# A change to a kernel

A Trainium2 kernel in raw Bass. Each change is traced through the code before it is run; then its result is given, and at the end why.

## The inputs

From the reference program:

~~~python
kernel_name = 'mk_gnn_resnorm_d1_gnn_r32_a475a3'
~~~

The reference program's inputs, by name, type and shape:

~~~text
x: float32 [3125, 128]
src: int32 [53125]
dst: int32 [53125]
edge_attr_64: float32 [53125, 64]
L0_gnn_eps: float32 [3]
L0_gnn_edge_W: float32 [3, 64, 128]
L0_gnn_edge_b: float32 [3, 128]
L0_gnn_W1: float32 [3, 128, 128]
L0_gnn_b1: float32 [3, 128]
L0_gnn_bn_g: float32 [3, 128]
L0_gnn_bn_b: float32 [3, 128]
L0_gnn_bn_mean: float32 [3, 128]
L0_gnn_bn_var: float32 [3, 128]
L0_gnn_W2: float32 [3, 128, 128]
L0_gnn_b2: float32 [3, 128]
L0_gnn_ln_g: float32 [128]
L0_gnn_ln_b: float32 [128]
~~~

## The kernel

This version passes the check below.

~~~python
import concourse.bass as bass
from concourse import mybir
from contextlib import ExitStack
NODES, FEAT, EDGE_FEAT, LAYERS, EDGES = 3125, 128, 64, 3, 53125
EPS = 1e-5
P = 128
BANK_COLS = 512
QUAD = 4
SLOTS = 8
MIXED = SLOTS - 1
BLOCK_QUADS = 4
BLOCK_TILES = QUAD * BLOCK_QUADS
BLOCKS_IN_BODY = SLOTS // BLOCK_QUADS
BODY_TILES = QUAD * SLOTS
BODIES = -(-EDGES // (P * BODY_TILES))
EDGE_TILES = BODIES * BODY_TILES
EDGES_PAD = EDGE_TILES * P
QUADS = EDGE_TILES // QUAD
BLOCKS = EDGE_TILES // BLOCK_TILES
NODE_TILE = -(-NODES // BLOCKS)
NODE_TILES = BLOCKS
NODES_PAD = NODE_TILES * NODE_TILE
WINDOW = 64
OVERLAP = BANK_COLS - NODE_TILE
GROUP = BANK_COLS // FEAT
GROUPS = -(-NODE_TILES // GROUP)
GROUP_COLS = GROUP * NODE_TILE
X_PARTS = 3
B2_PARTS = 3
TENSOR_TILES = 2
MIXED_POOL = QUAD - TENSOR_TILES
HOTS = 3 if TENSOR_TILES == 3 else 2
PLACES = {3: [("tile", 0), ("tile", 1), ("tile", 2), ("quad", MIXED)],
          2: [("tile", 0), None, ("tile", 1), ("quad", MIXED)]}[TENSOR_TILES]
USES = [u for u in (("quad", 0), ("quad", 1), ("quad", 2), PLACES[0], ("quad", 3), PLACES[1],
                    ("quad", 4), PLACES[2], ("quad", 5), PLACES[3], ("quad", 6)) if u]
NUSES = len(USES)
E_BANKS = 4
ORDER = [0, 1, 2, 3, 4, 5, 7, 6]
FIRST_ROWS = 2 * TENSOR_TILES * P
VECS = 6
def use(l, i, kind, n):
    return (l * BODIES + i) * NUSES + (USES.index((kind, n)) + 1)
def turn(l, i, k):
    return (l * BODIES + i) * SLOTS + (ORDER.index(k) + 1)
def node(l, t):
    return l * NODE_TILES + t + 1
def build(nc, x, attr, src, src_rows_in, dst, dst_first, edge_w, vecs, w1, w2, b2, ln_g, ln_b, tables, out):
    f32, i32, bf16 = mybir.dt.float32, mybir.dt.int32, mybir.dt.bfloat16
    ALU, ACT, AX = mybir.AluOpType, mybir.ActivationFunctionType, mybir.AxisListType
    NT = NODE_TILE
    with ExitStack() as ctx:
        def sb(name, shape, dt=f32):
            return ctx.enter_context(nc.sbuf_tensor(name, shape, dt))
        def sem(name):
            return ctx.enter_context(nc.semaphore(name))
        x_in = sb("x_in", [NT, NODE_TILES, FEAT])
        x_cur = sb("x_cur", [NT, NODE_TILES, FEAT])
        x_rest = sb("x_rest", [P, NODE_TILES, FEAT])
        result = x_rest[0:NT, :, :]
        x_parts = sb("x_parts", [NT, NODE_TILES, X_PARTS, FEAT], bf16)
        z_sum = sb("z_sum", [P, (NODE_TILES - 1) * NT + BANK_COLS])
        x_eps = sb("x_eps", [NT, 2, FEAT])
        zT = sb("zT", [P, 2, NT])
        hT = sb("hT", [P, 2, NT])
        norm = sb("norm", [NT, 2, FEAT])
        stats = sb("stats", [NT, NODE_TILES, 6])
        mean_var = sb("mean_var", [NT, NODE_TILES, 2])
        std = sb("std", [NT, NODE_TILES])
        rstd = sb("rstd", [NT, NODE_TILES])
        zT_all = z_sum[:, 0:NODES_PAD]
        hT_all = x_rest[:, :, :].rearrange("p t d -> p (t d)")[:, 0:NODES_PAD]
        we = sb("we", [EDGE_FEAT + 1, LAYERS, FEAT])
        w1_all = sb("w1_all", [P, LAYERS, FEAT])
        w1_cur = sb("w1_cur", [P, FEAT])
        w2_all = sb("w2_all", [P, LAYERS, FEAT])
        b2_rows = sb("b2_rows", [B2_PARTS, LAYERS, FEAT])
        b2_rest = sb("b2_rest", [B2_PARTS, LAYERS, FEAT])
        b2_part = sb("b2_part", [B2_PARTS, LAYERS, FEAT], bf16)
        b2_split = sb("b2_split", [B2_PARTS, LAYERS, FEAT], bf16)
        ones_b = sb("ones_b", [B2_PARTS, P], bf16)
        zeros_b = sb("zeros_b", [1, BANK_COLS], bf16)
        vec = sb("vec", [P, LAYERS, VECS])
        bn_std = sb("bn_std", [P, LAYERS])
        bn_scale = sb("bn_scale", [P, LAYERS])
        bn_bias = sb("bn_bias", [P, LAYERS])
        bn_tmp = sb("bn_tmp", [P, LAYERS])
        eps1 = sb("eps1", [P, LAYERS])
        eps_col = sb("eps_col", [P, 1])
        g_rows = sb("g_rows", [P, FEAT])
        b_rows = sb("b_rows", [P, FEAT])
        ident = sb("ident", [P, P])
        attr_t = sb("attr_t", [EDGE_FEAT + 1, BLOCKS_IN_BODY, BLOCK_TILES * P])
        src_t = sb("src_t", [P, BLOCKS_IN_BODY, BLOCK_TILES], i32)
        rows = sb("rows", [P, SLOTS, QUAD, FEAT])
        pre = sb("pre", [P, 4, QUAD * FEAT])
        msg = sb("msg", [P, 4, QUAD * FEAT])
        onehot = sb("onehot", [P, 4, QUAD, WINDOW])
        src_rows = sb("src_rows", [P, (BODIES + 1) * TENSOR_TILES * P], i32)
        src_hot = sb("src_hot", [NT, HOTS, NODE_TILES, P], bf16)
        node_i = sb("node_i", [P, NODE_TILES], i32)
        node_f = sb("node_f", [P, NODE_TILES])
        onehot_all = sb("onehot_all", [P, GROUP_COLS])
        iota_i = sb("iota_i", [P, BANK_COLS], i32)
        iota_f = sb("iota_f", [P, BANK_COLS])
        dst_i = sb("dst_i", [P, EDGE_TILES], i32)
        first_i = sb("first_i", [P, EDGE_TILES], i32)
        dst_f = sb("dst_f", [P, EDGE_TILES])
        first_f = sb("first_f", [P, EDGE_TILES])
        dst_rel = sb("dst_rel", [P, EDGE_TILES])
        base_i = sb("base_i", [P, QUADS], i32)
        col_f = sb("col_f", [P, QUADS])
        col_i = sb("col_i", [P, QUADS], i32)
        ends = sb("ends", [P, 4])
        misfits = sb("misfits", [P, 4])
        misfit = sb("misfit", [P, 1])
        ones = sb("ones", [P, 1])
        flag = sb("flag", [1, 1], i32)
        ps = ctx.enter_context(nc.psum_tensor("ps", [P, 8 * BANK_COLS], f32))
        def bank(b, n=BANK_COLS):
            return ps[:, b * BANK_COLS:b * BANK_COLS + n]
        def e_bank(kind, n):
            return bank(USES.index((kind, n)) % E_BANKS)
        def z_bank(h):
            return bank(E_BANKS + h)
        def zh_cols(h, second):
            return bank(6)[:, second * 256 + h * P:second * 256 + h * P + NT]
        def y_cols(h):
            return ps[0:NT, 7 * BANK_COLS + h * FEAT:7 * BANK_COLS + (h + 1) * FEAT]
        def buffer(k):
            return 3 if k == MIXED else k % 3
        x_loaded = sem("x_loaded")
        edges_loaded = sem("edges_loaded")
        rows_loaded = sem("rows_loaded")
        more_rows_loaded = sem("more_rows_loaded")
        weights_loaded = sem("weights_loaded")
        attr_loaded = [sem(f"attr_loaded{n}") for n in range(BLOCKS_IN_BODY)]
        src_loaded = [sem(f"src_loaded{n}") for n in range(BLOCKS_IN_BODY)]
        ident_zero = sem("ident_zero")
        iota_made = sem("iota_made")
        misfit_ready = sem("misfit_ready")
        misfit_sum = sem("misfit_sum")
        flag_ready = sem("flag_ready")
        eps_ready = sem("eps_ready")
        bn_std_ready = sem("bn_std_ready")
        tables_ready = sem("tables_ready")
        gathered = [sem(f"gathered{n}") for n in range(SLOTS)]
        bank_filled = sem("bank_filled")
        bank_taken = sem("bank_taken")
        hot_ready = sem("hot_ready")
        part_ready = [sem(f"part_ready{n}") for n in range(X_PARTS)]
        rest_ready = sem("rest_ready")
        msg_ready = sem("msg_ready")
        onehot_ready = sem("onehot_ready")
        segment_done = sem("segment_done")
        flushed = sem("flushed")
        w1_ready = sem("w1_ready")
        x_eps_ready = sem("x_eps_ready")
        xT_ready = sem("xT_ready")
        z_ready = sem("z_ready")
        h_ready = sem("h_ready")
        hT_ready = sem("hT_ready")
        y_ready = sem("y_ready")
        stats_ready = sem("stats_ready")
        var_ready = sem("var_ready")
        std_ready = sem("std_ready")
        rstd_ready = sem("rstd_ready")
        norm_ready = sem("norm_ready")
        x_ready = sem("x_ready")
        table_ready = sem("table_ready")
        dve_step = sem("dve_step")
        last_var = sem("last_var")
        last_std = sem("last_std")
        out_ready = sem("out_ready")
        out_stored = sem("out_stored")
        g_filled = sem("g_filled")
        g_taken = sem("g_taken")
        g_msg = sem("g_msg")
        g_hot = sem("g_hot")
        g_used = sem("g_used")
        g_layer = sem("g_layer")
        g_step = sem("g_step")
        waits_passed = {name: sem(f"waits_passed_{name}") for name in ("pool", "act", "dve", "pe")}
        block = ctx.enter_context(nc.Block())
        def wait_alone(eng, name, semaphore, value):
            eng.wait_ge(semaphore, value)
            eng.sem_inc(waits_passed[name], 1)
        def one(array, l):
            return array[:, bass.ds(l, 1), :].rearrange("p a d -> p (a d)")
        def groups():
            return [slice(g * GROUP, min((g + 1) * GROUP, NODE_TILES)) for g in range(GROUPS)]
        @block.sync
        def _(sp):
            sp.dma_start(dst_i[:, :], dst).then_inc(edges_loaded, 16)
            sp.dma_start(first_i[:, :], dst_first).then_inc(edges_loaded, 16)
            sp.dma_start(src_rows[:, 0:FIRST_ROWS], src_rows_in[:, 0:FIRST_ROWS]).then_inc(rows_loaded, 16)
            def load_src(i, n):
                sp.dma_start(src_t[:, n, :], src[bass.ds((i * BLOCKS_IN_BODY + n) * P, P), :]).then_inc(src_loaded[n], 16)
            def load_attr(i, n):
                sp.dma_start(attr_t[0:EDGE_FEAT, n, :],
                             attr[bass.ds((i * BLOCKS_IN_BODY + n) * EDGE_FEAT, EDGE_FEAT), :]).then_inc(attr_loaded[n], 16)
            sp.wait_ge(flag_ready, 1)
            general = sp.value_load(flag[0:1, 0:1])
            with sp.If(general == 0):
                with sp.Fori(0, LAYERS) as l:
                    with sp.Fori(0, BODIES) as i:
                        for n in range(BLOCKS_IN_BODY):
                            sp.wait_ge(bank_taken, use(l, i, "quad", min((n + 1) * BLOCK_QUADS, MIXED) - 1))
                            load_src(i, n)
                            sp.wait_ge(bank_filled, use(l, i, "quad", min((n + 1) * BLOCK_QUADS, MIXED) - 1))
                            load_attr(i, n)
            with sp.Else():
                with sp.Fori(0, LAYERS) as l:
                    with sp.Fori(0, BODIES) as i:
                        for n in range(BLOCKS_IN_BODY):
                            q = l * QUADS + i * SLOTS + (n + 1) * BLOCK_QUADS
                            sp.wait_ge(g_taken, q)
                            load_src(i, n)
                            load_attr(i, n)
            for g, ts in enumerate(groups()):
                sp.wait_ge(out_ready, g + 1)
                sp.dma_start(out[ts.start * NT:ts.stop * NT, :].rearrange("(t p) d -> p t d", p=NT),
                             result[:, ts, :]).then_inc(out_stored, 16)
            sp.wait_ge(out_stored, 16 * GROUPS)
        @block.gpsimd
        def _(pool):
            def gather(source, k, tiles=QUAD):
                for j in range(tiles):
                    c = (k % BLOCK_QUADS) * QUAD + j
                    pool.indirect_dma_start(
                        rows[:, k, j, :], None, source,
                        bass.IndirectOffsetOnAxis(ap=src_t[:, k // BLOCK_QUADS, c:c + 1], axis=0),
                    ).then_inc(gathered[k], 16)
            nc.gpsimd.iota(base_i[:, :], pattern=[[-NT, BLOCKS], [0, BLOCK_QUADS]], base=NT,
                           channel_multiplier=0).then_inc(iota_made, 1)
            nc.gpsimd.iota(iota_i[:, :], pattern=[[1, BANK_COLS]], base=0, channel_multiplier=0).then_inc(iota_made, 1)
            nc.gpsimd.iota(node_i[:, :], pattern=[[NT, NODE_TILES]], base=0, channel_multiplier=1).then_inc(iota_made, 1)
            nc.gpsimd.memset(ident[:, :], 0.0).then_inc(ident_zero, 1)
            pool.wait_ge(ident_zero, 1)
            nc.gpsimd.affine_select(out=ident[:, :], in_=ident[:, :], compare_op=ALU.not_equal, fill=1.0,
                                    base=0, pattern=[[-1, P]], channel_multiplier=1).then_inc(iota_made, 1)
            pool.wait_ge(flag_ready, 1)
            general = pool.value_load(flag[0:1, 0:1])
            for l, source in enumerate([x] + tables):
                with pool.If(general == 0):
                    if l >= 1:
                        pool.wait_ge(table_ready, 16 * NODE_TILES * l)
                    with pool.Fori(0, BODIES) as i:
                        for k in ORDER:
                            if k % BLOCK_QUADS == 0:
                                pool.wait_ge(src_loaded[k // BLOCK_QUADS], (i + (1 + l * BODIES)) * 16)
                            wait_alone(pool, "pool", bank_taken, use(l, i, "quad", k))
                            gather(source, k, MIXED_POOL if k == MIXED else QUAD)
                with pool.Else():
                    if l >= 1:
                        pool.wait_ge(table_ready, 16 * l)
                    with pool.Fori(0, BODIES) as i:
                        for k in range(SLOTS):
                            if k % BLOCK_QUADS == 0:
                                pool.wait_ge(src_loaded[k // BLOCK_QUADS], (i + (1 + l * BODIES)) * 16)
                            wait_alone(pool, "pool", g_taken, i * SLOTS + (l * QUADS + k + 1))
                            gather(source, k)
        @block.scalar
        def _(act):
            act.dma_start(x_in[:, :, :], x[0:NODES_PAD, :].rearrange("(t p) d -> p t d", p=NT)).then_inc(x_loaded, 16)
            for to, of in ((we, edge_w), (vec, vecs), (w1_all, w1), (w2_all, w2), (b2_rows, b2)):
                act.dma_start(to[:, :, :], of).then_inc(weights_loaded, 16)
            for to, of in ((g_rows, ln_g), (b_rows, ln_b)):
                act.dma_start(to[:, :], of).then_inc(weights_loaded, 16)
            act.dma_start(src_rows[:, FIRST_ROWS:], src_rows_in[:, FIRST_ROWS:]).then_inc(more_rows_loaded, 16)
            act.wait_ge(x_loaded, 16)
            nc.scalar.activation(x_cur[:, :, :], x_in[:, :, :], ACT.Copy).then_inc(x_ready, NODE_TILES)
            act.wait_ge(weights_loaded, 16 * 7)
            act.wait_ge(eps_ready, 1)
            nc.scalar.activation(bn_std[:, :], vec[:, :, 4], ACT.Sqrt, bias=eps_col[:, :]).then_inc(bn_std_ready, 1)
            act.wait_ge(tables_ready, 1)
            general = act.value_load(flag[0:1, 0:1])
            def scaled(l, t, h, upto=None):
                nc.scalar.activation(x_eps[:, h, :], one(x_cur, t), ACT.Identity,
                                     scale=eps1[0:NT, bass.ds(l, 1)]).then_inc(x_eps_ready, 1)
            def hidden(l, t, h, upto=None):
                wait_alone(act, "act", h_ready, node(l, upto or t))
                nc.scalar.activation(hT[:, h, :], zh_cols(h, 1), ACT.Relu, scale=bn_scale[:, bass.ds(l, 1)],
                                     bias=bn_bias[:, bass.ds(l, 1)]).then_inc(hT_ready, 1)
            def deviation(l, t, h, upto=None):
                act.wait_ge(var_ready, node(l, t))
                nc.scalar.activation(std[:, h:h + 1], mean_var[:, h, 1:2], ACT.Sqrt,
                                     bias=eps_col[0:NT, :]).then_inc(std_ready, 1)
            def features(l, t, h, upto=None):
                wait_alone(act, "act", norm_ready, node(l, t))
                nc.scalar.activation(one(x_cur, t), norm[:, h, :], ACT.Relu).then_inc(x_ready, 1)
                wait_alone(act, "act", x_ready, node(l, t) + NODE_TILES)
                for n, table in enumerate(tables):
                    with act.If(l == n):
                        act.dma_start(table[bass.ds(t * NT, NT), :], one(x_cur, t)).then_inc(table_ready, 16)
            def message(l, i, k):
                act.wait_ge(bank_taken, use(l, i, "quad", k) + NUSES)
                nc.scalar.activation(msg[:, buffer(k), :], pre[:, buffer(k), :], ACT.Relu).then_inc(msg_ready, 1)
            def body(l, i, nodes):
                t0, t1 = i * 2 - 2, i * 2 - 1
                if nodes:
                    scaled(l, t0, 0)
                message(l, i, 0)
                message(l, i, 1)
                if nodes:
                    hidden(l, t0, 0)
                message(l, i, 2)
                if nodes:
                    deviation(l, t0, 0)
                message(l, i, 3)
                if nodes:
                    scaled(l, t1, 1)
                message(l, i, 4)
                if nodes:
                    features(l, t0, 0)
                    hidden(l, t1, 1)
                message(l, i, 5)
                message(l, i, MIXED)
                if nodes:
                    deviation(l, t1, 1)
                message(l, i, 6)
                if nodes:
                    features(l, t1, 1)
            with act.If(general == 0):
                with act.Fori(0, LAYERS) as l:
                    wait_alone(act, "act", x_ready, (l + 1) * NODE_TILES)
                    nc.scalar.activation(w1_cur[:, :], one(w1_all, l), ACT.Copy).then_inc(w1_ready, 1)
                    nc.scalar.activation(x_parts[:, :, 0, :], x_cur[:, :, :], ACT.Copy).then_inc(part_ready[0], 1)
                    act.wait_ge(rest_ready, l + 1)
                    nc.scalar.activation(x_parts[:, :, 1, :], x_rest[0:NT, :, :], ACT.Copy).then_inc(part_ready[1], 1)
                    body(l, 0, False)
                    with act.Fori(1, BODIES) as i:
                        body(l, i, True)
                    last = ((NODE_TILES - 2, 0), (NODE_TILES - 1, 1))
                    for stage in (scaled, hidden, deviation, features):
                        for t, h in last:
                            stage(l, t, h, NODE_TILES - 1)
            with act.Else():
                with act.Fori(0, LAYERS) as l:
                    wait_alone(act, "act", x_ready, (l + 1) * NODE_TILES)
                    nc.scalar.activation(result, x_cur[:, :, :], ACT.Identity,
                                         scale=eps1[0:NT, bass.ds(l, 1)]).then_inc(x_eps_ready, 1)
                    with act.Fori(0, BODIES) as i:
                        for k in range(SLOTS):
                            act.wait_ge(g_taken, l * QUADS + i * SLOTS + (SLOTS + k + 1))
                            nc.scalar.activation(msg[:, k % 2, :], pre[:, k % 2, :], ACT.Relu).then_inc(g_msg, 1)
                    step = l * 6
                    wait_alone(act, "act", g_layer, l + 1)
                    nc.scalar.activation(w1_cur[:, :], one(w1_all, l), ACT.Copy).then_inc(w1_ready, 1)
                    for g, ts in enumerate(groups()):
                        n = (ts.stop - ts.start) * NT
                        ins = nc.scalar.activation(zT_all[:, g * GROUP_COLS:g * GROUP_COLS + n], bank(g, n), ACT.Copy)
                    ins.then_inc(g_step, 1)
                    wait_alone(act, "act", g_step, step + 2)
                    for g, ts in enumerate(groups()):
                        n = (ts.stop - ts.start) * NT
                        ins = nc.scalar.activation(hT_all[:, g * GROUP_COLS:g * GROUP_COLS + n], bank(g, n), ACT.Relu,
                                                   scale=bn_scale[:, bass.ds(l, 1)], bias=bn_bias[:, bass.ds(l, 1)])
                    ins.then_inc(g_step, 1)
                    act.wait_ge(var_ready, l + 1)
                    nc.scalar.activation(std[:, :], mean_var[:, :, 1], ACT.Sqrt, bias=eps_col[0:NT, :]).then_inc(std_ready, 1)
                    act.wait_ge(g_step, step + 5)
                    nc.scalar.activation(x_cur[:, :, :], result, ACT.Relu).then_inc(x_ready, NODE_TILES)
                    wait_alone(act, "act", x_ready, (l + 2) * NODE_TILES)
                    for n, table in enumerate(tables):
                        with act.If(l == n):
                            act.dma_start(table.rearrange("(t p) d -> p t d", p=NT), x_cur[:, :, :]
                                          ).then_inc(table_ready, 16)
                    act.sem_inc(g_step, 1)
            for g, ts in enumerate(groups()):
                act.wait_ge(last_var, g + 1)
                nc.scalar.activation(std[:, ts], mean_var[:, ts, 1], ACT.Sqrt, bias=eps_col[0:NT, :]).then_inc(last_std, 1)
        @block.vector
        def _(dve):
            done = [0]
            def step(ins):
                done[0] += 1
                ins.then_inc(dve_step, 1)
                dve.wait_ge(dve_step, done[0])
            nc.vector.memset(eps_col[:, :], EPS).then_inc(eps_ready, 1)
            nc.vector.memset(attr_t[EDGE_FEAT:EDGE_FEAT + 1, :, :], 1.0)
            nc.vector.memset(ones[:, :], 1.0)
            nc.vector.memset(zeros_b[:, :], 0.0)
            nc.vector.memset(b2_split[:, :, :], 0.0)
            step(nc.vector.memset(ones_b[:, :], 1.0))
            for semaphore, value in ((bank_filled, NUSES), (bank_taken, NUSES), (flushed, 2),
                                     (g_filled, SLOTS), (g_taken, SLOTS), (g_used, 1)):
                dve.sem_inc(semaphore, value)
            dve.wait_ge(edges_loaded, 32)
            dve.wait_ge(iota_made, 4)
            nc.vector.tensor_copy(dst_f[:, :], dst_i[:, :])
            step(nc.vector.tensor_copy(first_f[:, :], first_i[:, :]))
            nc.vector.tensor_tensor(dst_rel[:, :], dst_f[:, :], first_f[:, :], ALU.subtract)
            step(nc.vector.tensor_tensor(col_f[:, :], first_f[:, 0:EDGE_TILES:QUAD], base_i[:, :], ALU.add))
            nc.vector.tensor_reduce(ends[:, 0:1], dst_rel[:, :], AX.X, ALU.max)
            nc.vector.tensor_reduce(ends[:, 1:2], dst_rel[:, :], AX.X, ALU.min)
            nc.vector.tensor_reduce(ends[:, 2:3], col_f[:, :], AX.X, ALU.max)
            step(nc.vector.tensor_reduce(ends[:, 3:4], col_f[:, :], AX.X, ALU.min))
            nc.vector.tensor_scalar(misfits[:, 0:1], ends[:, 0:1], float(WINDOW), None, ALU.is_ge)
            nc.vector.tensor_scalar(misfits[:, 1:2], ends[:, 1:2], 0.0, None, ALU.is_lt)
            nc.vector.tensor_scalar(misfits[:, 2:3], ends[:, 2:3], float(BANK_COLS - WINDOW), None, ALU.is_gt)
            step(nc.vector.tensor_scalar(misfits[:, 3:4], ends[:, 3:4], 0.0, None, ALU.is_lt))
            nc.vector.tensor_reduce(misfit[:, :], misfits[:, :], AX.X, ALU.add).then_inc(misfit_ready, 1)
            step(nc.vector.tensor_copy(col_i[:, :], col_f[:, :]))
            dve.wait_ge(misfit_sum, 1)
            nc.vector.tensor_copy(flag[:, :], ps[0:1, 0:1]).then_inc(flag_ready, 1)
            step(nc.vector.tensor_copy(iota_f[:, :], iota_i[:, :]))
            step(nc.vector.tensor_copy(node_f[:, :], node_i[:, :]))
            dve.wait_ge(weights_loaded, 16 * 7)
            dve.wait_ge(bn_std_ready, 1)
            step(nc.vector.reciprocal(bn_tmp[:, :], bn_std[:, :]))
            step(nc.vector.tensor_tensor(bn_scale[:, :], bn_tmp[:, :], vec[:, :, 1], ALU.mult))
            step(nc.vector.tensor_tensor(bn_tmp[:, :], vec[:, :, 0], vec[:, :, 3], ALU.subtract))
            step(nc.vector.tensor_tensor(bn_bias[:, :], bn_tmp[:, :], bn_scale[:, :], ALU.mult))
            step(nc.vector.tensor_tensor(bn_bias[:, :], bn_bias[:, :], vec[:, :, 2], ALU.add))
            step(nc.vector.tensor_scalar(eps1[:, :], vec[:, :, 5], 1.0, None, ALU.add))
            for n in range(B2_PARTS):
                left = b2_rows if n == 0 else b2_rest
                step(nc.vector.tensor_copy(b2_part[:, :, :], left[:, :, :]))
                step(nc.vector.scalar_tensor_tensor(b2_split[:, :, :], b2_part[:, :, :], ident[0:B2_PARTS, n:n + 1],
                                                    b2_split[:, :, :], ALU.mult, ALU.add))
                step(nc.vector.tensor_tensor(b2_rest[:, :, :], left[:, :, :], b2_part[:, :, :], ALU.subtract))
            dve.sem_inc(tables_ready, 1)
            general = dve.value_load(flag[0:1, 0:1])
            def hot(tile, j):
                nc.vector.tensor_tensor(
                    src_hot[:, j % HOTS, :, :],
                    src_rows[0:NT, bass.ds(tile * P, P)].unsqueeze(1).to_broadcast([NT, NODE_TILES, P]),
                    node_f[0:NT, :].unsqueeze(2).to_broadcast([NT, NODE_TILES, P]),
                    ALU.is_equal).then_inc(hot_ready, 1)
            def add_rows(l, i, k):
                dve.wait_ge(bank_filled, use(l, i, "quad", k) + NUSES)
                n = MIXED_POOL if k == MIXED else QUAD
                dve.wait_ge(gathered[k], (i + 1 + l * BODIES) * (16 * n))
                nc.vector.tensor_tensor(pre[:, buffer(k), 0:n * FEAT], e_bank("quad", k)[:, 0:n * FEAT],
                                        rows[:, k, 0:n, :].rearrange("p j d -> p (j d)"),
                                        ALU.add).then_inc(bank_taken, 1)
            def add_parts(l, i, j):
                dve.wait_ge(bank_filled, use(l, i, "tile", j) + NUSES)
                c = (MIXED_POOL + j) * FEAT
                nc.vector.tensor_reduce(pre[:, 3, c:c + FEAT],
                                        e_bank("tile", j)[:, 0:X_PARTS * FEAT].rearrange("p (n d) -> p d n", n=X_PARTS),
                                        AX.X, ALU.add).then_inc(bank_taken, 1)
            def windows(l, i, k):
                nc.vector.tensor_tensor(
                    onehot[:, buffer(k), :, :],
                    iota_f[:, 0:WINDOW].unsqueeze(1).to_broadcast([P, QUAD, WINDOW]),
                    dst_rel[:, bass.ds(i * BODY_TILES + k * QUAD, QUAD)].unsqueeze(2).to_broadcast([P, QUAD, WINDOW]),
                    ALU.is_equal).then_inc(onehot_ready, 1)
            def flush(l, s, h, first=False):
                dve.wait_ge(flushed, l * BLOCKS + (s + 2))
                dve.wait_ge(segment_done, l * BLOCKS + (s + 1))
                if first:
                    nc.vector.tensor_copy(z_sum[:, 0:BANK_COLS], z_bank(h)).then_inc(flushed, 1)
                    return
                nc.vector.tensor_tensor(z_sum[:, bass.ds(s * NT, OVERLAP)], z_sum[:, bass.ds(s * NT, OVERLAP)],
                                        z_bank(h)[:, 0:OVERLAP], ALU.add)
                nc.vector.tensor_copy(z_sum[:, bass.ds(s * NT + OVERLAP, NT)], z_bank(h)[:, OVERLAP:]).then_inc(flushed, 1)
            def node_sum(l, t, h, upto=None):
                dve.wait_ge(flushed, l * BLOCKS + ((BLOCKS if upto else t + 2) + 2))
                dve.wait_ge(xT_ready, node(l, upto or t))
                nc.vector.tensor_tensor(zT[:, h, :], zh_cols(h, 0), z_sum[:, bass.ds((t + 1) * NT, NT)],
                                        ALU.add).then_inc(z_ready, 1)
            def node_stats(l, t, h, upto=None):
                dve.wait_ge(y_ready, node(l, upto or t))
                nc.vector.bn_stats(stats[:, h, :], y_cols(h)).then_inc(stats_ready, 1)
                wait_alone(dve, "dve", stats_ready, node(l, t))
                nc.vector.bn_aggr(mean_var[:, h, :], stats[:, h, :]).then_inc(var_ready, 1)
            def node_norm(l, t, h, upto=None):
                dve.wait_ge(std_ready, node(l, t))
                nc.vector.reciprocal(rstd[:, h:h + 1], std[:, h:h + 1]).then_inc(rstd_ready, 1)
                dve.wait_ge(var_ready, node(l, t))
                nc.vector.scalar_tensor_tensor(norm[:, h, :], y_cols(h), mean_var[:, h, 0:1], g_rows[0:NT, :],
                                               ALU.subtract, ALU.mult).then_inc(rstd_ready, 1)
                dve.wait_ge(rstd_ready, node(l, t) * 2)
                nc.vector.scalar_tensor_tensor(norm[:, h, :], norm[:, h, :], rstd[:, h:h + 1], b_rows[0:NT, :],
                                               ALU.mult, ALU.add).then_inc(norm_ready, 1)
            def body(l, i, nodes):
                t0, t1 = i * 2 - 2, i * 2 - 1
                def quad(k):
                    add_rows(l, i, k)
                    windows(l, i, k)
                def place(n):
                    if PLACES[n] == ("quad", MIXED):
                        quad(MIXED)
                    elif PLACES[n]:
                        j = PLACES[n][1]
                        hot(i * TENSOR_TILES + (j + 1), (j + 1) % TENSOR_TILES)
                        add_parts(l, i, j)
                if nodes:
                    flush(l, i * 2 - 1, 1)
                quad(0)
                if nodes:
                    node_sum(l, t0, 0)
                quad(1)
                quad(2)
                place(0)
                if nodes:
                    node_stats(l, t0, 0)
                quad(3)
                place(1)
                quad(4)
                if nodes:
                    node_norm(l, t0, 0)
                flush(l, i * 2, 0, first=not nodes)
                if nodes:
                    node_sum(l, t1, 1)
                place(2)
                quad(5)
                place(3)
                if nodes:
                    node_stats(l, t1, 1)
                quad(6)
                if nodes:
                    node_norm(l, t1, 1)
            with dve.If(general == 0):
                dve.wait_ge(rows_loaded, 16)
                hot(0, 0)
                with dve.Fori(0, LAYERS) as l:
                    dve.wait_ge(part_ready[0], l + 1)
                    nc.vector.tensor_tensor(x_rest[0:NT, :, :], x_cur[:, :, :], x_parts[:, :, 0, :],
                                            ALU.subtract).then_inc(rest_ready, 1)
                    dve.wait_ge(part_ready[1], l + 1)
                    nc.vector.tensor_tensor(x_parts[:, :, 2, :], x_rest[0:NT, :, :], x_parts[:, :, 1, :],
                                            ALU.subtract).then_inc(part_ready[2], 1)
                    body(l, 0, False)
                    dve.wait_ge(more_rows_loaded, 16)
                    with dve.Fori(1, BODIES) as i:
                        body(l, i, True)
                    flush(l, BLOCKS - 1, 1)
                    last = ((NODE_TILES - 2, 0), (NODE_TILES - 1, 1))
                    for stage in (node_sum, node_stats, node_norm):
                        for t, h in last:
                            stage(l, t, h, NODE_TILES - 1)
            with dve.Else():
                with dve.Fori(0, LAYERS) as l:
                    with dve.Fori(0, BODIES) as i:
                        for k in range(SLOTS):
                            q = l * QUADS + i * SLOTS + k
                            dve.wait_ge(g_filled, q + (SLOTS + 1))
                            dve.wait_ge(gathered[k], (i + 1 + l * BODIES) * (16 * QUAD))
                            nc.vector.tensor_tensor(pre[:, k % 2, :], bank(7), rows[:, k, :, :].rearrange("p j d -> p (j d)"),
                                                    ALU.add).then_inc(g_taken, 1)
                            for j in range(QUAD):
                                for g in range(GROUPS):
                                    dve.wait_ge(g_used, (q * QUAD + j) * GROUPS + (g + 1))
                                    nc.vector.tensor_scalar(
                                        onehot_all[:, :], iota_f[:, 0:GROUP_COLS], float(g * GROUP_COLS),
                                        dst_f[:, bass.ds(i * BODY_TILES + (k * QUAD + j), 1)],
                                        ALU.add, ALU.is_equal).then_inc(g_hot, 1)
                    at = l * 6
                    dve.wait_ge(g_step, at + 4)
                    for g, ts in enumerate(groups()):
                        for t in range(ts.start, ts.stop):
                            c = g * BANK_COLS + (t - ts.start) * FEAT
                            ins = nc.vector.bn_stats(stats[:, t, :], ps[0:NT, c:c + FEAT])
                    ins.then_inc(stats_ready, 1)
                    wait_alone(dve, "dve", stats_ready, l + 1)
                    for t in range(NODE_TILES):
                        ins = nc.vector.bn_aggr(mean_var[:, t, :], stats[:, t, :])
                    ins.then_inc(var_ready, 1)
                    dve.wait_ge(std_ready, l + 1)
                    nc.vector.reciprocal(rstd[:, :], std[:, :]).then_inc(rstd_ready, 1)
                    for g, ts in enumerate(groups()):
                        for t in range(ts.start, ts.stop):
                            c = g * BANK_COLS + (t - ts.start) * FEAT
                            ins = nc.vector.scalar_tensor_tensor(
                                result[:, t, :], ps[0:NT, c:c + FEAT], mean_var[:, t, 0:1], g_rows[0:NT, :],
                                ALU.subtract, ALU.mult)
                    ins.then_inc(norm_ready, 1)
                    dve.wait_ge(rstd_ready, l + 1)
                    dve.wait_ge(norm_ready, l + 1)
                    for t in range(NODE_TILES):
                        ins = nc.vector.scalar_tensor_tensor(
                            result[:, t, :], result[:, t, :], rstd[:, t:t + 1], b_rows[0:NT, :], ALU.mult, ALU.add)
                    ins.then_inc(g_step, 1)
            dve.wait_ge(x_ready, (LAYERS + 1) * NODE_TILES)
            def last_stats(ts):
                step(nc.vector.tensor_tensor(x_in[:, ts, :], x_in[:, ts, :], x_cur[:, ts, :], ALU.add))
                for t in range(ts.start, ts.stop):
                    ins = nc.vector.bn_stats(stats[:, t, :], x_in[:, t, :])
                step(ins)
                for t in range(ts.start, ts.stop):
                    ins = nc.vector.bn_aggr(mean_var[:, t, :], stats[:, t, :])
                ins.then_inc(last_var, 1)
            def last_norm(g, ts):
                dve.wait_ge(last_std, g + 1)
                step(nc.vector.reciprocal(rstd[:, ts], std[:, ts]))
                for t in range(ts.start, ts.stop):
                    ins = nc.vector.tensor_scalar(result[:, t, :], x_in[:, t, :], mean_var[:, t, 0:1], rstd[:, t:t + 1],
                                                  ALU.subtract, ALU.mult)
                ins.then_inc(out_ready, 1)
            for g, ts in enumerate(groups()):
                last_stats(ts)
                if g >= 1:
                    last_norm(g - 1, groups()[g - 1])
            last_norm(GROUPS - 1, groups()[-1])
        @block.tensor
        def _(pe):
            pe.wait_ge(misfit_ready, 1)
            nc.tensor.matmul(ps[0:1, 0:1], misfit[:, :], ones[:, :], start=True, stop=True).then_inc(misfit_sum, 1)
            pe.wait_ge(tables_ready, 1)
            general = pe.value_load(flag[0:1, 0:1])
            def edge_term(l, k, j, cols):
                c = ((k % BLOCK_QUADS) * QUAD + j) * P
                return nc.tensor.matmul(cols, attr_t[:, k // BLOCK_QUADS, c:c + P], one(we, l),
                                        start=True, stop=True, skip_group_check=True)
            def wait_bank(l, i, kind, n):
                at = USES.index((kind, n))
                if at >= E_BANKS:
                    pe.wait_ge(bank_taken, use(l, i, *USES[at - E_BANKS]) + NUSES)
                else:
                    last = max(u for u in range(NUSES) if u % E_BANKS == at)
                    pe.wait_ge(bank_taken, use(l, i, *USES[last]))
            def edge_terms(l, i, k):
                if k == 0:
                    pe.wait_ge(attr_loaded[0], (i + 1 + l * BODIES) * 16)
                wait_bank(l, i, "quad", k)
                for j in range(MIXED_POOL if k == MIXED else QUAD):
                    ins = edge_term(l, k, j, e_bank("quad", k)[:, j * FEAT:(j + 1) * FEAT])
                ins.then_inc(bank_filled, 1)
            def gather_tile(l, i, j):
                if j == 0:
                    pe.wait_ge(attr_loaded[1], (i + 1 + l * BODIES) * 16)
                    pe.wait_ge(part_ready[2], l + 1)
                wait_bank(l, i, "tile", j)
                to = e_bank("tile", j)
                edge_term(l, MIXED, MIXED_POOL + j, to[:, 0:FEAT])
                pe.wait_ge(hot_ready, (i + l * BODIES) * TENSOR_TILES + (j + 1))
                for t in range(NODE_TILES):
                    ins = nc.tensor.matmul(to[:, 0:X_PARTS * FEAT], src_hot[:, j % HOTS, t, :],
                                           x_parts[:, t, :, :].rearrange("p n d -> p (n d)"),
                                           start=False, stop=t == NODE_TILES - 1, skip_group_check=True)
                ins.then_inc(bank_filled, 1)
            def clear(l, i, h):
                pe.wait_ge(flushed, (l * BODIES + i) * 2 + (h + 1))
                nc.tensor.matmul(z_bank(h), ones_b[0:1, :], zeros_b[:, :], start=True, stop=False, skip_group_check=True)
            def scatter(l, i, k, cols):
                pe.wait_ge(onehot_ready, turn(l, i, k))
                pe.wait_ge(msg_ready, turn(l, i, k))
                h = k // BLOCK_QUADS
                for j in range(QUAD):
                    ins = nc.tensor.matmul(ps[:, bass.ds(cols[k] + (E_BANKS + h) * BANK_COLS, WINDOW)],
                                           msg[:, buffer(k), j * FEAT:(j + 1) * FEAT], onehot[:, buffer(k), j, :],
                                           start=False, stop=False, skip_group_check=True)
                if k in (BLOCK_QUADS - 1, ORDER[-1]):
                    ins.then_inc(segment_done, 1)
            def transposed(l, t, h, upto=None):
                pe.wait_ge(x_eps_ready, node(l, t))
                nc.tensor.matmul(zh_cols(h, 0), x_eps[:, h, :], ident[0:NT, 0:NT],
                                 start=True, stop=True, skip_group_check=True).then_inc(xT_ready, 1)
            def hidden(l, t, h, upto=None):
                pe.wait_ge(w1_ready, l + 1)
                pe.wait_ge(z_ready, node(l, upto or t))
                nc.tensor.matmul(zh_cols(h, 1), w1_cur[:, :], zT[:, h, :],
                                 start=True, stop=True, skip_group_check=True).then_inc(h_ready, 1)
            def output(l, t, h, upto=None):
                wait_alone(pe, "pe", hT_ready, node(l, upto or t))
                nc.tensor.matmul(y_cols(h), ones_b[:, 0:NT], one(b2_split, l), start=True, stop=False, skip_group_check=True)
                nc.tensor.matmul(y_cols(h), hT[:, h, :], one(w2_all, l),
                                 start=False, stop=True, skip_group_check=True).then_inc(y_ready, 1)
            def body(l, i, nodes):
                t0, t1 = i * 2 - 2, i * 2 - 1
                _, cols = nc.values_load_multi_w_load_instructions(
                    col_i[0:1, bass.ds(i * SLOTS, SLOTS)], engines=[mybir.EngineType.PE],
                    min_val=0, max_val=BANK_COLS - WINDOW)
                def place(n):
                    if PLACES[n] == ("quad", MIXED):
                        edge_terms(l, i, MIXED)
                    elif PLACES[n]:
                        gather_tile(l, i, PLACES[n][1])
                edge_terms(l, i, 0)
                if nodes:
                    transposed(l, t0, 0)
                edge_terms(l, i, 1)
                clear(l, i, 0)
                edge_terms(l, i, 2)
                scatter(l, i, 0, cols)
                if nodes:
                    hidden(l, t0, 0)
                place(0)
                scatter(l, i, 1, cols)
                if nodes:
                    output(l, t0, 0)
                scatter(l, i, 2, cols)
                edge_terms(l, i, 3)
                place(1)
                scatter(l, i, 3, cols)
                edge_terms(l, i, 4)
                if nodes:
                    transposed(l, t1, 1)
                clear(l, i, 1)
                place(2)
                scatter(l, i, 4, cols)
                if nodes:
                    hidden(l, t1, 1)
                edge_terms(l, i, 5)
                place(3)
                scatter(l, i, 5, cols)
                if nodes:
                    output(l, t1, 1)
                edge_terms(l, i, 6)
                scatter(l, i, 7, cols)
                scatter(l, i, 6, cols)
            with pe.If(general == 0):
                with pe.Fori(0, LAYERS) as l:
                    body(l, 0, False)
                    with pe.Fori(1, BODIES) as i:
                        body(l, i, True)
                    last = ((NODE_TILES - 2, 0), (NODE_TILES - 1, 1))
                    for stage in (transposed, hidden, output):
                        for t, h in last:
                            stage(l, t, h, NODE_TILES - 1)
            with pe.Else():
                with pe.Fori(0, LAYERS) as l:
                    pe.wait_ge(x_eps_ready, l + 1)
                    for g, ts in enumerate(groups()):
                        for t in range(ts.start, ts.stop):
                            c = g * BANK_COLS + (t - ts.start) * NT
                            nc.tensor.matmul(ps[:, c:c + NT], result[:, t, :], ident[0:NT, 0:NT],
                                             start=t == ts.start, stop=False, skip_group_check=True)
                    with pe.Fori(0, BODIES) as i:
                        for k in range(SLOTS):
                            q = l * QUADS + i * SLOTS + k
                            if k % BLOCK_QUADS == 0:
                                pe.wait_ge(attr_loaded[k // BLOCK_QUADS], (i + 1 + l * BODIES) * 16)
                            pe.wait_ge(g_taken, q + SLOTS)
                            for j in range(QUAD):
                                ins = edge_term(l, k, j, bank(7)[:, j * FEAT:(j + 1) * FEAT])
                            ins.then_inc(g_filled, 1)
                            pe.wait_ge(g_msg, q + 1)
                            for j in range(QUAD):
                                for g in range(GROUPS):
                                    pe.wait_ge(g_hot, (q * QUAD + j) * GROUPS + (g + 1))
                                    nc.tensor.matmul(bank(g, GROUP_COLS), msg[:, k % 2, j * FEAT:(j + 1) * FEAT],
                                                     onehot_all[:, :], start=False, stop=False,
                                                     skip_group_check=True).then_inc(g_used, 1)
                    pe.wait_ge(g_used, (l + 1) * (EDGE_TILES * GROUPS) + 1)
                    pe.sem_inc(g_layer, 1)
                    at = l * 6
                    pe.wait_ge(w1_ready, l + 1)
                    pe.wait_ge(g_step, at + 1)
                    for g, ts in enumerate(groups()):
                        n = (ts.stop - ts.start) * NT
                        ins = nc.tensor.matmul(bank(g, n), w1_cur[:, :], zT_all[:, g * GROUP_COLS:g * GROUP_COLS + n],
                                               start=True, stop=True, skip_group_check=True)
                    ins.then_inc(g_step, 1)
                    wait_alone(pe, "pe", g_step, at + 3)
                    for g, ts in enumerate(groups()):
                        n = ts.stop - ts.start
                        nc.tensor.matmul(ps[0:NT, g * BANK_COLS:g * BANK_COLS + n * FEAT], ones_b[:, 0:NT],
                                         b2_split[:, bass.ds(l, 1), :].to_broadcast([B2_PARTS, n, FEAT]),
                                         start=True, stop=False, skip_group_check=True)
                        for t in range(ts.start, ts.stop):
                            c = g * BANK_COLS + (t - ts.start) * FEAT
                            ins = nc.tensor.matmul(ps[0:NT, c:c + FEAT], hT_all[:, t * NT:(t + 1) * NT], one(w2_all, l),
                                                   start=False, stop=t == ts.stop - 1, skip_group_check=True)
                    ins.then_inc(g_step, 1)
def kernel(**inputs):
    import numpy as np
    import concourse.bacc as bacc
    from concourse.bass_utils import run_bass_kernel_spmd
    def pad(a, n, value=0):
        a = np.asarray(a)
        filled = np.full((n,) + a.shape[1:], value, a.dtype)
        filled[:a.shape[0]] = a
        return filled
    def rows(name, n):
        a = np.asarray(inputs[name])
        return np.ascontiguousarray(np.broadcast_to(a[None], (n,) + a.shape))
    dst = pad(inputs["dst"], EDGES_PAD, NODES).reshape(EDGE_TILES, P)
    src = pad(inputs["src"], EDGES_PAD)
    tensor_src = src.reshape(BODIES, SLOTS, QUAD * P)[:, MIXED, MIXED_POOL * P:]
    attr = pad(inputs["edge_attr_64"], EDGES_PAD)
    eps = np.broadcast_to(np.asarray(inputs["L0_gnn_eps"])[:, None], (LAYERS, FEAT))
    columns = [inputs["L0_gnn_" + k] for k in ("b1", "bn_g", "bn_b", "bn_mean", "bn_var")] + [eps]
    arrays = {
        "x": pad(inputs["x"], NODES_PAD),
        "attr": attr.reshape(BLOCKS, BLOCK_TILES * P, EDGE_FEAT).transpose(0, 2, 1).reshape(BLOCKS * EDGE_FEAT, -1),
        "src": src.reshape(BLOCKS, BLOCK_TILES, P).transpose(0, 2, 1).reshape(BLOCKS * P, BLOCK_TILES),
        "src_rows": np.broadcast_to(np.concatenate([tensor_src, tensor_src[:1]]).reshape(1, -1),
                                    (P, (BODIES + 1) * TENSOR_TILES * P)),
        "dst": dst.T,
        "dst_first": np.broadcast_to(np.repeat(dst[::QUAD, 0], QUAD), (P, EDGE_TILES)),
        "edge_w": np.concatenate([np.asarray(inputs["L0_gnn_edge_W"]),
                                  np.asarray(inputs["L0_gnn_edge_b"])[:, None]], 1).transpose(1, 0, 2),
        "vecs": np.stack([np.asarray(c) for c in columns], -1).transpose(1, 0, 2),
        "w1": np.asarray(inputs["L0_gnn_W1"]).transpose(1, 0, 2),
        "w2": np.asarray(inputs["L0_gnn_W2"]).transpose(1, 0, 2),
        "b2": rows("L0_gnn_b2", B2_PARTS),
        "ln_g": rows("L0_gnn_ln_g", P),
        "ln_b": rows("L0_gnn_ln_b", P),
    }
    arrays = {k + "_dram": np.ascontiguousarray(v) for k, v in arrays.items()}
    nc = bacc.Bacc("TRN2", target_bir_lowering=False, num_devices=1)
    args = [nc.dram_tensor(k, v.shape, mybir.dt.from_np(v.dtype), kind="ExternalInput").ap() for k, v in arrays.items()]
    tables = [nc.dram_tensor(f"table{n}_dram", (NODES_PAD, FEAT), mybir.dt.float32, kind="Internal").ap()
              for n in range(LAYERS - 1)]
    out = nc.dram_tensor("out_dram", (NODES_PAD, FEAT), mybir.dt.float32, kind="ExternalOutput").ap()
    build(nc, *args, tables, out)
    result = run_bass_kernel_spmd(nc, [arrays], core_ids=[0])
    return result.results[0]["out_dram"][:NODES]
~~~

## The check

Each version is built for the chip and then run in the instruction-level simulator with its race detector on. The run must end, and the outputs must be finite and agree with the reference within bounds. A version can fail by a data race, a semaphore race, a deadlock, NaN or inf, wrong values, a read of memory that it has not written, or a refusal by the build. The simulator fills memory that was never written with NaN and refuses most reads of bytes that still belong to an earlier tile. The race detector takes semaphore waits and drains, with what follows from them, as order. Queue order serves between TensorE's matmuls and transposes, except in the row-tile case below; on another engine it does not order a compute instruction's write after an earlier compute instruction's read, whatever the distance. It also counts as data races, when nothing orders them, two engines on one PSUM bank and 32-partition quadrant, reads included; two matmuls from different row tiles of one tiling mode into one bank and quadrant; and two Pool instructions in which different Q7 cores both read or both write the same 16 partitions, the cores being counted from each operand's start partition. A wait on an engine's compute instruction covers its earlier compute instructions. Most reads of SBUF or PSUM bytes last written under another tensor's name are refused, padding included.

## Change 1, to the kernel above

~~~diff
--- before.py
+++ after.py
@@ -180,7 +180,7 @@
         g_used = sem("g_used")
         g_layer = sem("g_layer")
         g_step = sem("g_step")
-        waits_passed = {name: sem(f"waits_passed_{name}") for name in ("pool", "act", "dve", "pe")}
+        waits_passed = {name: sem(f"waits_passed_{name}") for name in ("sp", "pool", "act", "dve", "pe")}
         block = ctx.enter_context(nc.Block())
         def wait_alone(eng, name, semaphore, value):
             eng.wait_ge(semaphore, value)
@@ -199,24 +199,30 @@
             def load_attr(i, n):
                 sp.dma_start(attr_t[0:EDGE_FEAT, n, :],
                              attr[bass.ds((i * BLOCKS_IN_BODY + n) * EDGE_FEAT, EDGE_FEAT), :]).then_inc(attr_loaded[n], 16)
+            for n in range(BLOCKS_IN_BODY):
+                load_src(0, n)
+                load_attr(0, n)
             sp.wait_ge(flag_ready, 1)
             general = sp.value_load(flag[0:1, 0:1])
             with sp.If(general == 0):
                 with sp.Fori(0, LAYERS) as l:
                     with sp.Fori(0, BODIES) as i:
                         for n in range(BLOCKS_IN_BODY):
-                            sp.wait_ge(bank_taken, use(l, i, "quad", min((n + 1) * BLOCK_QUADS, MIXED) - 1))
-                            load_src(i, n)
-                            sp.wait_ge(bank_filled, use(l, i, "quad", min((n + 1) * BLOCK_QUADS, MIXED) - 1))
-                            load_attr(i, n)
+                            for k in range(n * BLOCK_QUADS, (n + 1) * BLOCK_QUADS):
+                                tiles = MIXED_POOL if k == MIXED else QUAD
+                                wait_alone(sp, "sp", gathered[k], (i + 1 + l * BODIES) * (16 * tiles))
+                            load_src(i + 1, n)
+                            sp.wait_ge(bank_filled, use(l, i, "quad", min((n + 1) * BLOCK_QUADS, MIXED) - 1) + NUSES)
+                            load_attr(i + 1, n)
             with sp.Else():
                 with sp.Fori(0, LAYERS) as l:
                     with sp.Fori(0, BODIES) as i:
                         for n in range(BLOCKS_IN_BODY):
-                            q = l * QUADS + i * SLOTS + (n + 1) * BLOCK_QUADS
-                            sp.wait_ge(g_taken, q)
-                            load_src(i, n)
-                            load_attr(i, n)
+                            for k in range(n * BLOCK_QUADS, (n + 1) * BLOCK_QUADS):
+                                wait_alone(sp, "sp", gathered[k], (i + 1 + l * BODIES) * (16 * QUAD))
+                            load_src(i + 1, n)
+                            sp.wait_ge(g_taken, l * QUADS + i * SLOTS + (SLOTS + (n + 1) * BLOCK_QUADS))
+                            load_attr(i + 1, n)
             for g, ts in enumerate(groups()):
                 sp.wait_ge(out_ready, g + 1)
                 sp.dma_start(out[ts.start * NT:ts.stop * NT, :].rearrange("(t p) d -> p t d", p=NT),
@@ -768,6 +774,8 @@
     def rows(name, n):
         a = np.asarray(inputs[name])
         return np.ascontiguousarray(np.broadcast_to(a[None], (n,) + a.shape))
+    def twice(blocks):
+        return np.concatenate([blocks, blocks[:BLOCKS_IN_BODY]])
     dst = pad(inputs["dst"], EDGES_PAD, NODES).reshape(EDGE_TILES, P)
     src = pad(inputs["src"], EDGES_PAD)
     tensor_src = src.reshape(BODIES, SLOTS, QUAD * P)[:, MIXED, MIXED_POOL * P:]
@@ -776,8 +784,8 @@
     columns = [inputs["L0_gnn_" + k] for k in ("b1", "bn_g", "bn_b", "bn_mean", "bn_var")] + [eps]
     arrays = {
         "x": pad(inputs["x"], NODES_PAD),
-        "attr": attr.reshape(BLOCKS, BLOCK_TILES * P, EDGE_FEAT).transpose(0, 2, 1).reshape(BLOCKS * EDGE_FEAT, -1),
-        "src": src.reshape(BLOCKS, BLOCK_TILES, P).transpose(0, 2, 1).reshape(BLOCKS * P, BLOCK_TILES),
+        "attr": twice(attr.reshape(BLOCKS, BLOCK_TILES * P, EDGE_FEAT).transpose(0, 2, 1)).reshape(-1, BLOCK_TILES * P),
+        "src": twice(src.reshape(BLOCKS, BLOCK_TILES, P).transpose(0, 2, 1)).reshape(-1, BLOCK_TILES),
         "src_rows": np.broadcast_to(np.concatenate([tensor_src, tensor_src[:1]]).reshape(1, -1),
                                     (P, (BODIES + 1) * TENSOR_TILES * P)),
         "dst": dst.T,
~~~

### Trace

1. The hunks, in order.
   - `waits_passed` gains `"sp"`: one more semaphore.
   - SP issues `load_src(0, n)` and `load_attr(0, n)` for n = 0, 1 before `flag_ready`. These write `src_t`, `attr_t` rows 0:64, and increment `src_loaded[n]`, `attr_loaded[n]`.
   - Windowed path: SP waits on `gathered[k]` for the block's four slots, then `load_src(i + 1, n)`; it waits on `bank_filled` with `+ NUSES`, then `load_attr(i + 1, n)`.
   - General path: the same with `16 * QUAD` and `g_taken`.
   - Host: `twice` appends the first two blocks to `attr` and `src`.

2. Sizes. 53125 / 4096 rounds up to BODIES = 13; EDGE_TILES = 416, QUADS = 104, BLOCKS = 26. USES is quad0, quad1, quad2, tile0, quad3, quad4, tile1, quad5, quad7, quad6, so NUSES = 10.

3. DRAM indices. `load_src(i + 1, n)` at i = 12, n = 1 starts at (26 + 1)·128 = 3456 and ends at 3584. `twice` gives 28 blocks, 28·128 = 3584 rows. For attr, 27·64 = 1728 to 1792 = 28·64. The accesses are exactly in bounds. Blocks 26 and 27 are copies of 0 and 1, so the load issued at i = 12 holds body 0 for the next layer. `reshape(-1, BLOCK_TILES)` follows a `(blocks, P, 16)` array and the attr reshape follows `(blocks, 64, 2048)`; layouts stay the same.

4. Load numbering. The initial load brings each semaphore to 16, and iteration (l, i) brings it to (l·13 + i + 2)·16. Pool waits `(i + (1 + l * BODIES)) * 16`, PE the same on attr. (0,0) needs 16: initial load. (0,1) needs 32: load issued in (0,0), contents body 1. (1,0) needs 224: issued in (0,12), the 14th load, contents block 26 = body 0. (2,12) needs 624: issued in (2,11). The load issued in (2,12) is surplus and has no reader. The numbering agrees.

5. Can `load_src(i + 1, n)` overwrite indices a gather still reads? `gather` for slot k reads `src_t[:, k // 4, ...]`, so block 0 serves k = 0..3 and block 1 serves 4..7. SP waits for all four. Per body, slots other than 7 issue four DMAs, 64; slot 7 issues MIXED_POOL = 2, 32. At (0,0) the waits are 64, 64, 64, 64, then 64, 64, 64, 32; at (1,0) they are 14·64 = 896 and 448; at (2,12), 2496 and 1248. Each is the whole total issued so far. The Trainium skill's DMA page says only the full count means all data landed, and a completed gather has used its offsets. No other reader of `src_t` exists.

6. Could a later body's gather increments meet SP's `gathered` wait early? Slot k's gathers in body i+1 follow Pool's `src_loaded[k // 4]` wait for that body (taken at k = 0 and k = 4; ORDER puts 5, 7, 6 after 4). That count needs `load_src(i + 1, n)`, which SP issues only after its four waits. So no mixing occurs, with DVE's wait held as before by Pool's `bank_taken` wait. The mixing DMA page warns about, two in-flight DMAs sharing a semaphore, is limited to the four whose sum is awaited.

7. `src_loaded[n]`: can the next +16 arrive before Pool's wait passes? It is issued after gathers that Pool issued behind that wait. The two writes of `src_t` block n are ordered by the same chain.

8. `attr_t` block 0: SP waits use(l,i,quad,3) + 10, which is 5 + 10 = 15 at (0,0). `bank_filled` starts at 10 from DVE, and PE adds one per use in USES order; 15 means quad 3 done. Readers of block 0 are quads 0 to 3. Block 1: min(8,7) − 1 = 6, use 10, wait value 20: quad 6, the last use. Readers tile 0, quad 4, tile 1, quad 5, quad 7 and quad 6 all lie at or before it. A middle trip, (1,5): use = 18·10 + 5 = 185, waits 195 and 200. The Trainium skill's TensorE page says matmuls complete in program order, so the increment covers earlier readers.

9. Is `attr_loaded[1]` always awaited before its next increment? PE waits at `gather_tile` j = 0, which is `place(0)`, before quad 4 and before quad 6 is filled. `attr_loaded[0]` is awaited at k = 0, ahead of quad 3. Each new increment therefore follows the wait. The DVE's initial `sem_inc(bank_filled, 10)` precedes `tables_ready`, which PE awaits, so 15 cannot be met by a mixture without PE's five.

10. Early DMAs against startup. DVE's memset touches row 64 of `attr_t`; the load covers partitions 0 to 63. They share no bytes. `src_t` has no other writer. Pool and PE wait on the load semaphores before reading.

11. Deadlock. At (l,i) SP needs gathers 0..3, quad 3 filled, gathers 4..7, quad 6 filled. Both blocks' loads for (l,i) were issued in the previous iteration or before the loops. Quad 3 waits for bank use quad 0 of the same body, taken by DVE after `gathered[0]`; tile 0 needs `attr_loaded[1]`, also already issued. Pool's gathers need `bank_taken` of the preceding body, which has its loads too. At a layer change, SP has issued (l+1, 0)'s loads before blocking on `gathered`; Pool then needs `table_ready`, supplied by ACT without SP. The last trip ends with quad 6 of (2,12), after which output proceeds. No cycle forms.

12. General path. `g_taken` starts at 8; waits are 12 for n = 0 and 16 for n = 1 at (0,0), i.e. quads 3 and 7 added by DVE, after PE's `g_filled`. All `edge_term` reads of that block are over. `gathered` uses 64 for every slot, matching `gather(source, k)` with QUAD. PE awaits `attr_loaded` at k = 0 and 4. The same chains close.

13. Operands. `sem_inc` on SP is the form the other four engines use, and the count reaches 3·13·8 = 312. Semaphores total well under the 256 on the core, of which some are reserved. `bass.ds` with an integer start and with i + 1 matches existing forms. The surplus final loads are not awaited; they write SBUF that nothing reads or rewrites, from initialised DRAM, so no conflicting access remains.

14. Forecast: the riskiest new access is `load_src(i + 1, n)` overwriting live indices; `wait_alone(sp, "sp", gathered[k], ...)` over all four slots with the right tile counts closes it. A small doubt remains over the unawaited last loads. A pass is expected.

Verdict before the run: it passes the check (chance of passing: 88 in 100).

### Result

The version failed with a semaphore race.

~~~text
SemaphoreRace: The program ends on core 0 but no engine of the core is ordered after these semaphore increments. Wait for each on core 0 before the program ends (a plain Pool drain also waits for Pool's own DMAs):
  semaphore $105 attr_loaded0: SP (I-112) (incremented it to 640)
  semaphore $106 attr_loaded1: SP (I-141) (incremented it to 640)
  semaphore $107 src_loaded0: SP (I-98) (incremented it to 640)
  semaphore $108 src_loaded1: SP (I-131) (incremented it to 640)
~~~

## Trying a fix

The message says that the run ends with no engine ordered after the increments to 640 on `attr_loaded0`, `attr_loaded1`, `src_loaded0` and `src_loaded1`. Each semaphore gets one load before the loops and one per trip of 3 * 13 = 39 trips, so 40 * 16 = 640. The highest wait of Pool and PE is 39 * 16 = 624. The change's `load_src(i + 1, n)` and `load_attr(i + 1, n)` at (2, 12) thus make the surplus. Steps 4 and 13 saw these loads, but step 13 took absent readers for safety; a DMA in flight still needs its completion awaited. Both paths issue the surplus, so this repair waits for 640 on all four on either path. SP's common tail does that once and keeps the prefetch.

~~~diff
--- before.py
+++ after.py
@@ -229,4 +229,7 @@
                              result[:, ts, :]).then_inc(out_stored, 16)
             sp.wait_ge(out_stored, 16 * GROUPS)
+            for n in range(BLOCKS_IN_BODY):
+                sp.wait_ge(src_loaded[n], 16 * (LAYERS * BODIES + 1))
+                sp.wait_ge(attr_loaded[n], 16 * (LAYERS * BODIES + 1))
         @block.gpsimd
         def _(pool):
~~~

The four added waits ask for 16 * 40 = 640, exactly the total that either path issues, so SP ends after every load. They sit behind the output wait, hold back no other engine and cannot deadlock, since every counted DMA is already issued by then. No memory or semaphore is added. The remaining risk is a fault that the end-of-program check hid, which is likely small. Chance of passing: 95 in 100.

The patched version passed the check.

The pass confirms that awaiting the full total on all four semaphores in SP's tail cures the fault; the patched version was not run on a chip. One run takes only one side of `general == 0`, so the other side rests on the same count in the code. The prefetch is kept whole and only the kernel's end is held back. The surplus loads are still issued, and the check names no other fault on the side that ran.

## Why change 1 failed

The check's message gives the rule: some engine must be ordered after every DMA's completion increment before the program ends. Before the change, Pool or PE awaited every load. SP's wait on `out_stored` did not cover these four increments, as the message shows.

Harm on a chip is unclear: the loads likely land during the last layer, but that page wants a DMA semaphore at 0 at first use, which a late increment could upset.

The trace in hindsight. Step 13 went wrong. It says "The surplus final loads are not awaited" and closes them because "no conflicting access remains". It weighed only the memory side and assumed without checking that a completion increment nobody awaits is harmless at the program's end.

Step 4 already held the fact and, unlike step 13, did not take it for safety: "The load issued in (2,12) is surplus and has no reader". Setting the final total beside the last wait would have shown the gap. Step 14 admits a "small doubt" over these loads, does not test it, and wrongly expects a pass.

The patched version's pass leaves the ordering conclusions of steps 5 to 9 standing for the branch that ran.

To carry over. When a load is moved one trip ahead and the last trip still issues it, compare each DMA semaphore's final total with the largest value any engine awaits. A transfer without a reader still needs some engine ordered after its completion increment before the program ends: by a wait or, for Pool's own DMAs, a plain Pool drain.
